# A change to a kernel

A Trainium2 kernel in raw Bass. Each change is traced through the code before it is run; then its result is given, and at the end why.

## The inputs

The reference program's inputs, by name, type and shape:

~~~text
x: float32 [2, 2048, 512]
ctx_768: float32 [2, 128, 384]
g_xattn: float32 [2]
g_ffn: float32 [2]
L0_xattn_Wq: float32 [512, 512]
L0_xattn_bq: float32 [512]
L0_xattn_Wkv: float32 [1024, 384]
L0_xattn_bkv: float32 [1024]
L0_xattn_Wo: float32 [512, 512]
L0_xattn_bo: float32 [512]
L0_ffn_w_router: float32 [512]
L0_ffn_W_qkv: float32 [1536, 512]
L0_ffn_W_out: float32 [512, 512]
L0_ffn_g1: float32 [512]
L0_ffn_g2: float32 [512]
L0_ffn_W1: float32 [1365, 512]
L0_ffn_W2: float32 [1365, 512]
L0_ffn_W3: float32 [512, 1365]
L1_xattn_Wq: float32 [512, 1024]
L1_xattn_Wk: float32 [384, 1024]
L1_xattn_Wv: float32 [384, 1024]
L1_xattn_Wo: float32 [1024, 512]
L1_xattn_bo: float32 [512]
L1_ffn_w1: float32 [2048, 512]
L1_ffn_conv_w: float32 [2048, 1, 3]
L1_ffn_conv_b: float32 [2048]
L1_ffn_w2: float32 [512, 2048]
~~~

## The kernel

This version passes the check below. Parts that the changes do not touch are left out, as marked.

~~~python
from contextlib import ExitStack, contextmanager
import numpy as np
import concourse.bass as bass
from concourse import mybir
ALU = mybir.AluOpType
ACT = mybir.ActivationFunctionType
AX = mybir.AxisListType
F32 = mybir.dt.float32
F32R = mybir.dt.float32r
BF16 = mybir.dt.bfloat16
I8 = mybir.dt.int8
I32 = mybir.dt.int32
P = 128
NB = 2
S = 2048
D = 512
KD = D // P
CTX = 128
DC = 384
KC = DC // P
H = 16
TILE = 512
# ... lines 23 to 25 left out
HG = 4
GROUPS = H // HG
CAP = 256
HALVES = CAP // P
SEL = NB * CAP
# ... lines 31 to 33 left out
MC = DH2 // P
# ... lines 35 to 42 left out
    def sem(name):
        handles.append(nc.alloc_semaphore(name=prefix + name))
        return handles[-1]
# ... lines 46 to 48 left out
def need(eng, sem, value):
    if not (isinstance(value, int) and value <= 0):
        eng.wait_ge(sem, value)
# ... lines 52 to 71 left out
def constants(nc, ctx, io):
    c = {}
    def sb(name, shape, dt):
        c[name] = ctx.enter_context(nc.sbuf_tensor(name, shape, dt))
        return c[name]
    ident, identb = sb("ident", [P, P], F32), sb("identb", [P, P], BF16)
    ones = sb("ones", [P, P], F32)
    pick = sb("pick", [P, HG, P], BF16)
    half = sb("minus_half", [P, SUB], F32)
    graw, gates = sb("gates_raw", [P, 4], F32), sb("gates", [P, 4], F32)
    made, loaded = ctx.enter_context(nc.semaphore("const_made")), ctx.enter_context(nc.semaphore("gates_loaded"))
# ... lines 83 to 85 left out
        def _(sp):
            for n, name in enumerate(("g_xattn", "g_ffn")):
                sp.dma_start(graw[:, 2 * n:2 * n + 2],
                             io[name].rearrange("(a n) -> a n", a=1).to_broadcast([P, 2])).then_inc(loaded, 16)
# ... lines 90 to 106 left out
        def _(act):
            act.wait_ge(loaded, 32)
            act.activation(gates[:, :], graw[:, :], ACT.Tanh).then_inc(tanhs, 1)
    return c
def context_tensors(nc, ctx, L):
    sb = lambda n, s, d: ctx.enter_context(nc.sbuf_tensor(L["name"] + n, s, d))
    kh, kl = (sb(n, [P, L["inner"] // P, NB, CTX], F32R) for n in ("k_high", "k_low"))
    return kh, kl, sb("V", [P, NB, L["inner"]], F32)
class ContextStage:
    def __init__(self, nc, ctx, sem, io, L, kept_tensors, banks, side=None):
        sb = lambda n, s: ctx.enter_context(nc.sbuf_tensor(L["name"] + n, s, F32, side=side))
        inner, MT = L["inner"], L["inner"] // P
        self.io, self.L, self.banks = io, L, banks
        self.kh, self.kl, self.V = kept_tensors
        self.cT, self.wk, self.wv = sb("ctxT", [P, KC, NB * CTX]), sb("wk", [P, KC, inner]), sb("wv", [P, KC, inner])
        self.kT = sb("kT", [P, MT, NB, CTX])
        if L["bias"]:
            self.bk, self.bv = sb("bk", [P, MT]), sb("bv", [P, inner])
        self.loaded, self.made, self.kept_k, self.kept_v, self.high, self.low = (
            sem("kv_" + n) for n in ("loaded", "made", "kept_k", "kept_v", "high", "low"))
# ... lines 127 to 129 left out
        rows = lambda x: x.rearrange("(k p) n -> p k n", p=P)
        io, L = self.io, self.L
# ... lines 132 to 140 left out
    def multiply(self, pe, tiles=None):
# ... lines 142 to 155 left out
    def keep_k(self, act, tiles=None):
# ... lines 157 to 173 left out
    def keep_v(self, act, parts=None):
# ... lines 175 to 183 left out
NC = S // P
def chosen_tensors(nc, ctx):
    sb = lambda n, s, d=F32: ctx.enter_context(nc.sbuf_tensor("S_" + n, s, d, side="right"))
# ... lines 187 to 193 left out
def narrow_attention(nc, io, cst, L, chosen):
    dh, inner = L["dh"], L["inner"]
    QT = inner // P
    name = L["name"]
    scale = float(dh) ** -0.5
# ... lines 199 to 202 left out
    with stage_semaphores(nc, name) as sem, ExitStack() as ctx, ExitStack() as main:
        sb = lambda n, s, d=F32: main.enter_context(nc.sbuf_tensor(name + n, s, d))
# ... lines 205 to 212 left out
        tok, one = keep("tok", [P, CHUNKS, 2], BF16), keep("one", [P, 1], BF16)
# ... lines 214 to 219 left out
        kh, kl, V = context_tensors(nc, main, L)
        wqh, wql = sb("wq_high", [P, KD, inner], F32R), sb("wq_low", [P, KD, inner], F32R)
        bq, bo = sb("bq", [P, QT]), sb("bo", [P, D])
        X = sb("x", [P, SUB, D])
        xt = [sb(f"xT{i}", [P, KD, P]) for i in range(2)]
        xh, xl = sb("xT_high", [P, KD, TILE], F32R), sb("xT_low", [P, KD, TILE], F32R)
        qh, ql = sb("q_high", [P, QT, TILE], F32R), sb("q_low", [P, QT, TILE], F32R)
        oT = [sb("oT0", [P, QT, TILE]), oT_last]
        wq = oT_last[:, :, :].rearrange("p q n -> p (q n)").rearrange("p (k n) -> p k n", k=KD)
        pr = sb("probs", [P, HG, TILE])
        rz = sb("rz", [P, TILE])
        stats, mv = sb("stats", [P, SUB, BN]), sb("mv", [P, SUB, 2])
        var, rstd = sb("var", [P, SUB]), sb("rstd", [P, SUB])
        mx = sb("mx", [P, SUB, HG])
        m2 = sb("m2", [P, SUB, P], BF16)
        mT = sb("mT", [P, TILE], BF16)
# ... lines 236 to 244 left out
        OB = ctx.enter_context(nc.psum_tensor(name + "OB", [P, TILE], F32))
        ZB = ctx.enter_context(nc.psum_tensor(name + "ZB", [P, TILE], F32))
# ... lines 247 to 252 left out
        w_in, b_in, k_in = sem("w_in"), sem("b_in"), sem("rank_consts_in")
# ... lines 254 to 256 left out
        wo_ok, bo_ok, m2z = sem("wo_scaled"), sem("bo_scaled"), sem("m2_zeroed")
# ... lines 258 to 260 left out
        m_mm, m_mx, m_hi, m_lo, m_tr, m_te = (sem(n) for n in (
            "m_scores", "m_max", "m_hi", "m_lo", "m_transposed", "mT_ready"))
        s_mm, s_ex = sem("s_made"), sem("probs_ready")
        z_mm, pv, z_r, o_ok = sem("z_made"), sem("pv_made"), sem("rz_ready"), sem("oT_ready")
# ... lines 265 to 272 left out
        part, ranked, hots, found, id_kept, id_ok = (sem(n) for n in (
# ... lines 274 to 320 left out
        def normalise(act, s):
            q = chunk_at(s, ROUTE)
            if q is not None:
# ... lines 324 to 328 left out
                act.activation(N2[n % 2][:, c, :], R[n % 2][:, c, :], ACT.Identity, bias=shift[:, c:c + 1],
                               scale=rstd2[:, c:c + 1]).then_inc(p_xn, 1)
        def add_gated(act, s):
            q = chunk_at(s, ROUTE)
            if q is not None:
                (n, c), k = divmod(q, SUB), q + 1
                act.wait_ge(p_sh, 3 * k)
                act.wait_ge(p_xn, k)
                act.wait_ge(p_st, k)
                act.activation(R[n % 2][:, c, :], R[n % 2][:, c, :], ACT.Identity, bias=offset[:, c:c + 1],
                               scale=gain[:, c:c + 1]).then_inc(p_done, 1)
# ... lines 340 to 445 left out
        def choose(dve, s):
            for b in range(NB):
                cols, end = slice(b * NC, (b + 1) * NC), NC * (b + 1)
# ... lines 449 to 474 left out
        block = main.enter_context(nc.Block())
        @block.sync
        def _(sp):
            rows = lambda x: x.rearrange("(k p) n -> p k n", p=P)
# ... lines 479 to 503 left out
        def _(pool):
# ... lines 505 to 510 left out
            def low_x(n, c):
                pool.wait_ge(x_hi, SUB * n + c + 1)
                pool.tensor_tensor(xl[:, :, c * P:(c + 1) * P], xt[c % 2][:, :, :], xh[:, :, c * P:(c + 1) * P].bitcast(F32),
                                   ALU.subtract).then_inc(x_lo, 1)
# ... lines 515 to 543 left out
        def _(act):
            def keep_xT(n, c):
                act.wait_ge(x_tr, SUB * n + c + 1)
                need(act, x_lo, SUB * n + c - 1)
                act.activation(xt[c % 2][:, :, :], TX[:, :, :], ACT.Copy).then_inc(x_te, 1)
# ... lines 549 to 551 left out
                act.activation(xh[:, :, c * P:(c + 1) * P], xt[c % 2][:, :, :], ACT.Copy).then_inc(x_hi, 1)
            def keep_mT(k):
                act.wait_ge(m_tr, k + 1)
                act.activation(mT[:, :], mps, ACT.Copy).then_inc(m_te, 1)
            def keep_q(n, m, bank=PJ):
                act.wait_ge(q_mm, QT * n + m + 1)
                act.activation(qh[:, m, :], bank[:, :], ACT.Identity, bias=bq[:, m:m + 1]).then_inc(q_hi, 1)
            def guess_rz(k):
                need(act, o_ok, k - 1)
                act.wait_ge(z_mm, k)
                act.activation(rz[:, :], ZB[:, :], ACT.Ln).then_inc(z_ln, 1)
                act.wait_ge(z_ln, k)
                act.activation(rz[:, :], rz[:, :], ACT.Exp, scale=-1.0).then_inc(z_ex, 1)
# ... lines 565 to 567 left out
            act.wait_ge(w_in, 32)
            for k in range(KD):
                act.activation(wqh[:, k, :], wq[:, k, :], ACT.Copy).then_inc(wq_hi, 1)
# ... lines 571 to 577 left out
            for k in range(QT):
                act.activation(wo[:, k, :], wo[:, k, :], ACT.Copy, scale=tg).then_inc(wo_ok, 1)
            keep_mT(0)
            for s in range(SLOTS):
                n, j = divmod(s, GROUPS)
                last = n == STEPS - 1
                for g in range(HG):
                    act.wait_ge(s_mm, HG * s + g + 1)
                    act.activation(pr[:, g, :], SC[:, g, :], ACT.Exp, scale=scale).then_inc(s_ex, 1)
                if not last:
                    keep_q(n + 1, j)
                guess_rz(s + 1)
                normalise(act, s)
                turn_x = j == GROUPS - 1 and n + 2 < STEPS
                if turn_x:
                    keep_xT(n + 2, 0)
                    keep_xT(n + 2, 1)
                if s + 1 < SLOTS:
                    keep_mT(s + 1)
# ... lines 597 to 606 stand in the diff
            def transpose_x(n, c):
                pe.wait_ge(ln_x, SUB * n + c + 1)
                need(pe, x_te, SUB * n + c)
                if c == 0:
                    need(pe, fin, SUB * (n - 3) + SUB - 1)
                for k in range(KD):
                    mm = pe.transpose(TX[:, k, :], X[:, c, k * P:(k + 1) * P], ident[:, :])
                mm.then_inc(x_tr, 1)
            def project_q(n, m, bank=PJ, banks=1):
                pe.wait_ge(x_hi, SUB * (n + 1))
                pe.wait_ge(x_lo, SUB * (n + 1))
                need(pe, q_ev, QT * n + m + 1 - banks)
                for k in range(KD):
                    for w, x in ((wqh, xh), (wql, xh), (wqh, xl)):
                        mm = pe.matmul(bank[:, :], w[:, k, m * P:(m + 1) * P], x[:, k, :],
                                       start=k == 0 and x is xh and w is wqh, stop=k == KD - 1 and x is xl)
                mm.then_inc(q_mm, 1)
            def scores_for_max(s):
                n, j = divmod(s, GROUPS)
                pe.wait_ge(q_ev, s + 1)
                for c in range(SUB):
                    toks = slice(c * P, (c + 1) * P)
                    for g, f in heads_of():
                        mm = pe.matmul(SC[:, g, toks], qh[f, j, toks], kh[f, j, n // LAPS, :], start=True, stop=True)
                mm.then_inc(m_mm, 1)
            def turn_maxima(k):
                pe.wait_ge(m_lo, k + 1)
                for c in range(SUB):
                    mm = pe.transpose(mps[:, c * P:(c + 1) * P], m2[:, c, :], cst["identb"][:, :])
                mm.then_inc(m_tr, 1)
            def weigh(s):
                n, j = divmod(s, GROUPS)
                for g in range(HG):
                    v = (HG * j + g) * dh
                    mm = pe.matmul(OB[g * PV:(g + 1) * PV, :], V[:, n // LAPS, v:v + PV], pr[:, g, :],
                                   start=True, stop=True)
                mm.then_inc(pv, 1)
            def rank_free(s):
                need(pe, row_kept, s - ROW + 1)
                need(pe, sum_kept, sum(summed_at(i) is not None for i in range(s + 1)))
# ... lines 647 to 657 left out
            pe.wait_ge(stage.low, 1)
            scores_for_max(0)
            turn_maxima(0)
            for s in range(SLOTS):
# ... lines 662 to 664 left out
                pe.wait_ge(m_te, s + 1)
# ... lines 666 to 669 left out
                for g, f in heads_of():
                    pe.matmul(SC[:, g, :], cst["pick"][f, g, :], mT[f, :], start=False, stop=True).then_inc(s_mm, 1)
# ... lines 672 to 675 left out
                pe.wait_ge(s_ex, HG * (s + 1))
# ... lines 677 to 712 left out
        def _(dve):
# ... lines 714 to 743 left out
            def maxima(k):
                dve.wait_ge(m_mm, k + 1)
                dve.tensor_reduce(mx[:, :, :], SC[:, :, :].rearrange("p g (c x) -> p c g x", x=CTX),
                                  AX.X, ALU.max).then_inc(m_mx, 1)
                dve.wait_ge(m_mx, k + 1)
                need(dve, m_tr, k)
                m = by_slot(m2[:, :, :])
                dve.tensor_copy(m[:, :, :, 0], mx[:, :, :]).then_inc(m_hi, 1)
                dve.wait_ge(m_hi, k + 1)
                dve.tensor_tensor(m[:, :, :, 1], mx[:, :, :], m[:, :, :, 0], ALU.subtract).then_inc(m_lo, 1)
            def divide(s):
                dve.wait_ge(pv, s + 1)
                dve.tensor_tensor(oT[s // GROUPS % 2][:, s % GROUPS, :], OB[:, :], rz[:, :], ALU.mult).then_inc(o_ok, 1)
# ... lines 757 to 791 left out
                def _(sp):
                    stage.load(sp)
                    prefetch(sp)
                    for n in (STEPS - 2, STEPS - 1):
                        store(sp, n)
                    for par in range(2):
                        sp.wait_ge(stored[par], 32 * LAPS)
                @block.gpsimd
                def _(pool):
                    for c in range(SUB):
                        post_scales(pool, STEPS - 1, c)
                    gather(pool, 1)
                    pool.wait_ge(chosen["got"], 16 * 2 * NB * HALVES)
# ... lines 805 to 835 left out
                def _(dve):
                    for s in range(SLOTS, VIRTUAL):
                        add_out(dve, s)
                        score(dve, s)
                        compare(dve, s)
                        choose(dve, s)
                    stage.low_k(dve)
        spare_banks = [SC[:, HG - 1, :], TXF, PJ[:, :]]
        yield finish, spare_banks
def wide_attention(nc, io, cst, L, context=None):
    dh, inner = L["dh"], L["inner"]
    QT = inner // P
# ... lines 848 to 850 left out
    scale = float(dh) ** -0.5
    tg = cst["gates"][:, L["gate"]:L["gate"] + 1]
    with stage_semaphores(nc, name) as sem, ExitStack() as ctx:
        sb = lambda n, s, d=F32: ctx.enter_context(nc.sbuf_tensor(name + n, s, d))
        kh, kl, V = context or context_tensors(nc, ctx, L)
        RING, OT = 2 * QG, QT // QG
# ... lines 857 to 859 left out
        X = sb("x", [P, SUB, D])
# ... lines 861 to 863 left out
        qh, ql = sb("q_high", [P, RING, TILE], F32R), sb("q_low", [P, RING, TILE], F32R)
# ... lines 865 to 868 left out
        oT = sb("oT", [P, 2, 2, OT, TILE], F32R)
        oh, ol = [oT[:, i, 0, :, :] for i in range(2)], [oT[:, i, 1, :, :] for i in range(2)]
        of = sb("o", [P, TILE]) if QG == 1 else None
        pr = sb("probs", [P, HG, TILE])
        rz = sb("rz", [P, TILE])
        stats, mv = sb("stats", [P, SUB, BN]), sb("mv", [P, SUB, 2])
        var, rstd = sb("var", [P, SUB]), sb("rstd", [P, SUB])
        mx = sb("mx", [P, SUB, HG])
        m2 = sb("m2", [P, SUB, P], BF16)
        mT = sb("mT", [P, TILE], BF16)
# ... lines 879 to 899 left out
        OB = ctx.enter_context(nc.psum_tensor(name + "OB", [P, TILE], F32))
        ZB = ctx.enter_context(nc.psum_tensor(name + "ZB", [P, TILE], F32))
# ... lines 902 to 905 left out
        w_in, b_in = sem("w_in"), sem("b_in")
# ... lines 907 to 910 left out
        wo_sc, wo_hi, wo_lo, bo_ok, m2z = (sem(n) for n in ("wo_scaled", "wo_high", "wo_low", "bo_scaled", "m2_zeroed"))
# ... lines 912 to 914 left out
        m_mm, m_mx, m_hi, m_lo, m_tr, m_te = (sem(n) for n in (
            "m_scores", "m_max", "m_hi", "m_lo", "m_transposed", "mT_ready"))
        s_mm, s_ex = sem("s_made"), sem("probs_ready")
        z_mm, pv, z_r = sem("z_made"), sem("pv_made"), sem("rz_ready")
        o_ok, o_hi, o_lo = sem("o_divided"), sem("oT_high"), sem("oT_low")
# ... lines 920 to 943 left out
        block = ctx.enter_context(nc.Block())
# ... lines 945 to 1075 left out
            def keep_mT(k):
                act.wait_ge(m_tr, k + 1)
                act.activation(mT[:, :], mps, ACT.Copy).then_inc(m_te, 1)
# ... lines 1079 to 1156 left out
        def _(pe):
# ... lines 1158 to 1182 left out
            def scores_for_max(n, par, j):
                pe.wait_ge(q_ev, QT * n + QG * (j + 1))
                for t in range(QG):
                    i = QG * j + t
                    for c in range(SUB):
                        toks = slice(c * P, (c + 1) * P)
                        for g, f in heads_of(t):
                            mm = pe.matmul(SC[:, g, toks], qh[f, i % RING, toks], kh[f, i, par, :], start=True, stop=True)
                mm.then_inc(m_mm, 1)
            def turn_maxima(k):
                pe.wait_ge(m_lo, k + 1)
                for c in range(SUB):
                    mm = pe.transpose(mps[:, c * P:(c + 1) * P], m2[:, c, :], cst["identb"][:, :])
                mm.then_inc(m_tr, 1)
            def weigh(n, par, j, t):
                if t:
                    pe.wait_ge(o_lo, QT * n + QG * j + t)
                elif QG > 1:
                    need(pe, o_lo, QT * n + QG * j)
                for g in range(HG):
                    v = (HG * j + g) * dh + t * PV
                    mm = pe.matmul(OB[g * PV:(g + 1) * PV, :], V[:, par, v:v + PV], pr[:, g, :],
                                   start=True, stop=True)
                mm.then_inc(pv, 1)
# ... lines 1207 to 1218 left out
            def step(lap, par):
                n = 2 * lap + par
                first = isinstance(lap, int) and n == 0
                last = is_last(lap, par, 1)
                for j in range(GROUPS):
# ... lines 1224 to 1235 left out
                    units = [] if first and j < 2 or first and QG == 1 else out_units(lap, par, j)
# ... lines 1237 to 1306 left out
        def _(dve):
# ... lines 1308 to 1388 left out
            def maxima(k):
                dve.wait_ge(m_mm, k + 1)
                dve.tensor_reduce(mx[:, :, :], SC[:, :, :].rearrange("p g (c x) -> p c g x", x=CTX),
                                  AX.X, ALU.max).then_inc(m_mx, 1)
                dve.wait_ge(m_mx, k + 1)
                need(dve, m_tr, k)
                m = by_slot(m2[:, :, :])
                dve.tensor_copy(m[:, :, :, :, 0], by_head(mx[:, :, :])).then_inc(m_hi, 1)
                dve.wait_ge(m_hi, k + 1)
                dve.tensor_tensor(m[:, :, :, :, 1], by_head(mx[:, :, :]), m[:, :, :, :, 0], ALU.subtract).then_inc(m_lo, 1)
            def divide(n, par, j, t):
                dve.wait_ge(pv, QT * n + QG * j + t + 1)
                if QG == 1 and j == 0:
                    need(dve, w_mm, UNITS * (n - 1))
                if QG > 1 and t == 0 and j % 2 == 0:
                    need(dve, w_mm, UNITS * n - SUB if j == 0 else UNITS * n)
                if QG == 1:
                    need(dve, o_lo, QT * n + j)
                dve.tensor_tensor(of[:, :] if QG == 1 else OB[:, :], OB[:, :], rz[:, :], ALU.mult).then_inc(o_ok, 1)
# ... lines 1408 to 1420 left out
            def step(lap, par):
                n = 2 * lap + par
                first = isinstance(lap, int) and n == 0
# ... lines 1424 to 1468 left out
def layout(a):
    a = {k: np.asarray(v) for k, v in a.items()}
    c = np.ascontiguousarray
    kv = a["L0_xattn_Wkv"].reshape(H, 2, 32, DC)
# ... lines 1473 to 1487 left out
WP = 16
WH = WP // 2
WW = DH2 * D // P // WH
def weight_buffers(nc, ctx, sem, mean):
    sb = lambda n, s, d=F32: ctx.enter_context(nc.sbuf_tensor("W_" + n, s, d))
    return {"raw": [sb(f"raw{i}", [P, WW]) for i in range(2)], "whole": [sb(f"whole{i}", [P, WW], BF16) for i in range(2)],
            "tot": sb("tot", [P, WP]), "sums": sb("sums", [P, 2]), "inv": sb("inv", [P, 2]), "mean": mean,
            "magic": sb("magic", [P, 1]),
            "loaded": [sem(f"w_loaded{i}") for i in range(2)], "stored": [sem(f"w_stored{i}") for i in range(2)],
            **{n: sem("w_" + n) for n in ("summed", "spread", "folded", "means", "inverse", "rounded", "capped",
                                          "ready", "magic_ok")}}
def load_piece(sp, io, wb, i):
    w, j = wb["raw"][i % 2][:, :], i % WH
    if i < WH:
        parts = DH2 // WW
        source = io["w1T"].rearrange("(k p) n -> p k n", p=P)[:, j // parts, j % parts * WW:(j % parts + 1) * WW]
# ... lines 1504 to 1508 left out
def measure_piece(act, wb, i):
    act.wait_ge(wb["loaded"][i % 2], 16 * (i // 2 + 1))
    need(act, wb["summed"], i - 1)
    act.activation(wb["whole"][i % 2][:, :], wb["raw"][i % 2][:, :], ACT.Abs, accum_out=wb["tot"][:, i:i + 1])\
       .then_inc(wb["summed"], 1)
def weight_means(dve, wb, spread):
    dve.wait_ge(wb["spread"], 1)
    dve.tensor_reduce(wb["sums"][:, :], spread.rearrange("p (w q) -> p w q", w=2), AX.X, ALU.add)\
# ... lines 1517 to 1522 left out
def round_piece(act, wb, i):
    act.wait_ge(wb["loaded"][i % 2], 16 * (WH + i // 2 + 1))
    act.activation(wb["raw"][i % 2][:, :], wb["raw"][i % 2][:, :], ACT.Identity, bias=wb["magic"][:, :],
                   scale=wb["inv"][:, i // WH:i // WH + 1]).then_inc(wb["rounded"], 1)
def cap_piece(dve, wb, i):
    raw = wb["raw"][i % 2][:, :]
    dve.wait_ge(wb["rounded"], i + 1)
    dve.tensor_scalar(raw, raw, ROUND, 1.0, ALU.subtract, ALU.min).then_inc(wb["capped"], 1)
    dve.wait_ge(wb["capped"], i + 1)
    if i >= 2:
        dve.wait_ge(wb["stored"][i % 2], 16 * (i // 2))
    dve.tensor_scalar(wb["whole"][i % 2][:, :], raw, -1.0, None, ALU.max).then_inc(wb["ready"], 1)
def store_piece(sp, io, wb, i):
    sp.wait_ge(wb["ready"], i + 1)
    sp.dma_start(io["w1b_d" if i < WH else "w2b_d"][:, i % WH * WW:(i % WH + 1) * WW], wb["whole"][i % 2][:, :])\
      .then_inc(wb["stored"][i % 2], 16)
def choice_layer(nc, io, cst, context, mean, chosen, narrow, finish, banks):
    NS = NB * HALVES
    HD = D // H
    QT = D // P
    scale = float(HD) ** -0.5
    tgf = cst["gates"][:, 2:3]
# ... lines 1545 to 1551 stand in the diff
        def prefetch(sp):
            rows = lambda x: x.rearrange("(k p) n -> p k n", p=P)
            for n, g in enumerate(("g1", "g2")):
                sp.dma_start(gf[:, n, :], io[g].rearrange("(a n) -> a n", a=1).to_broadcast([P, D])).then_inc(w_in, 16)
            sp.dma_start(maskf[:, :, :], io["c_masks"]).then_inc(w_in, 16)
            sp.dma_start(wqkv[:, :, :], rows(io["WqkvT"])).then_inc(w_in, 16)
            sp.dma_start(wout[:, :, :], rows(io["WoutT"])).then_inc(later_in, 16)
        with ExitStack() as early:
# ... lines 1560 to 1567 stand in the diff
        wb = weight_buffers(nc, ctx, sem, mean)
        def norm_dve(dve, x, g, tag, stat, ve, sc, out):
            for n in range(NS):
                dve.tensor_tensor_reduce(hn[:, n, :], x[:, n, :], x[:, n, :], 1.0, 0.0, ALU.mult, ALU.add,
                                         ss[:, n:n + 1]).then_inc(stat, 1)
            dve.wait_ge(stat, NS)
            dve.tensor_scalar(ss[:, :], ss[:, :], 1.0 / D, RMS_EPS, ALU.mult, ALU.add).then_inc(ve, 1)
            dve.wait_ge(sc, 1)
            for n in range(NS):
                dve.scalar_tensor_tensor(out=hn[:, n, :], in0=x[:, n, :], scalar=rs[:, n:n + 1], in1=gf[:, g, :],
                                         op0=ALU.mult, op1=ALU.mult).then_inc(out, 1)
        def norm_pool(pool, ve, sc):
            pool.wait_ge(ve, 1)
            pool.tensor_tensor(rs[:, :], ss[:, :], cst["minus_half"][:, 0:NS], ALU.pow).then_inc(sc, 1)
        def transpose_pe(pe, out, turned):
            pe.wait_ge(out, NS)
            for k in range(KD):
# ... lines 1585 to 1656 stand in the diff
                for i in range(WP):
# ... lines 1658 to 1767 stand in the diff
        stat, ve, sc, out, turned, kept = (sem("3" + n) for n in ("stat", "var", "rstd", "normed", "turned", "hT"))
        with nc.Block() as block:
            @block.sync
            def _(sp):
                full = (MF - 1) * P
                sp.dma_start(w3[:, 0:MF - 1, :], io["W3T"][0:full, :].rearrange("(k p) n -> p k n", p=P))\
                  .then_inc(w3_in, 16)
                sp.dma_start(w3[0:DFF - full, MF - 1, :], io["W3T"][full:DFF, :]).then_inc(w3_in, 16)
                for i in range(2):
                    load_piece(sp, io, wb, i)
            @block.tensor
            def _(pe):
                pe.matmul(PS[:, 0, 0:WP], cst["ones"][:, :], wb["tot"][:, :], start=True, stop=True)\
                  .then_inc(wb["spread"], 1)
                pe.wait_ge(later_in, 48)
                for n in range(NS):
                    for k in range(KD):
                        mm = pe.matmul(PS[:, 4 + n, :], hT[:, k, n * P:(n + 1) * P], wout[:, k, :],
                                       start=k == 0, stop=k == KD - 1)
                    mm.then_inc(made, 1)
                transpose_pe(pe, out, turned)
            @block.vector
            def _(dve):
                weight_means(dve, wb, PS[:, 0, 0:WP])
                for n in range(NS):
                    dve.wait_ge(made, n + 1)
                    dve.tensor_tensor(xs[:, n, :], PS[:, 4 + n, :], xs[:, n, :], ALU.add).then_inc(added, 1)
                    dve.scalar_tensor_tensor(out=base[:, n, :], in0=PS[:, 4 + n, :], scalar=tgf, in1=base[:, n, :],
                                             op0=ALU.mult, op1=ALU.add).then_inc(based, 1)
                dve.wait_ge(added, NS)
                norm_dve(dve, xs, 1, "3", stat, ve, sc, out)
            @block.gpsimd
            def _(pool):
                norm_pool(pool, ve, sc)
                pool.memset(wb["magic"][:, :], ROUND).then_inc(wb["magic_ok"], 1)
            @block.scalar
            def _(act):
                for k in range(KD):
                    act.wait_ge(turned, k + 1)
                    act.activation(hT[:, k, :], PS[:, k, :], ACT.Copy).then_inc(kept, 1)
        made1, made2, silu, gated, made3, summed, put = (sem("4" + n) for n in (
            "gate_made", "up_made", "silu", "gated", "down_made", "summed", "scattered"))
        with ExitStack() as c4:
            sg = c4.enter_context(nc.sbuf_tensor("C_silu", [P, 2, SEL], F32))
            with nc.Block() as block:
                @block.sync
                def _(sp):
                    for i in range(WP):
                        store_piece(sp, io, wb, i)
                        if i + 2 < WP:
                            load_piece(sp, io, wb, i + 2)
                    for i in range(2):
                        sp.wait_ge(wb["stored"][i], 16 * WP // 2)
# ... lines 1821 to 1840 left out
                def _(act):
                    for m in range(MF):
                        w = min(P, DFF - m * P)
                        act.wait_ge(made1, m + 1)
                        if m >= 2:
                            act.wait_ge(gated, m - 1)
                        act.activation(sg[0:w, m % 2, :], PS[0:w, m % 2, :], ACT.Silu).then_inc(silu, 1)
                        for i in range(m * WP // MF, (m + 1) * WP // MF):
                            round_piece(act, wb, i)
# ... lines 1850 to 1864 left out
                def _(pool):
                    for n in range(NS):
                        pool.wait_ge(summed, n + 1)
                        pool.indirect_dma_start(io["x1_d"], bass.IndirectOffsetOnAxis(ap=idx[:, n:n + 1], axis=0),
                                                base[:, n, :], None).then_inc(put, 16)
                    pool.wait_ge(put, 16 * NS)
# ... lines 1871 to 1881 left out
def ternary_layer(nc, io, cst, mean):
    tg = cst["gates"][:, 3:4]
    with stage_semaphores(nc, "E_") as sem, ExitStack() as ctx:
        sb = lambda n, s, d=F32: ctx.enter_context(nc.sbuf_tensor("E_" + n, s, d))
# ... lines 1886 to 1893 left out
        rsq, rsh, hh = sb("rs_q", [2 * STEPS, 1]), sb("rs_halo", [P, 2 * STEPS]), sb("hh", [P, MC, 2 * STEPS])
# ... lines 1895 to 1917 left out
        sp_mm, q8, qb, o_mm, o_ok = sem("ru_spread"), sem("y_int8"), sem("y_bf16"), sem("out_made"), sem("out_added")
# ... lines 1919 to 1926 left out
        block = ctx.enter_context(nc.Block())
# ... lines 1928 to 1971 left out
        def _(pe):
            identb, ident = cst["identb"], cst["ident"]
# ... lines 1974 to 2072 left out
        def _(act):
# ... lines 2074 to 2076 left out
            def to_bf16(n, c):
                act.wait_ge(q8, SUB * n + c + 1)
                need(act, o_mm, SUB * (n - 1) + c + 1)
                toks = slice(c * P, (c + 1) * P)
                act.activation(yb[:, :, toks], y8[:, :, toks], ACT.Copy).then_inc(qb, 1)
            def products(n, p):
# ... lines 2083 to 2085 left out
                act.activation(U[i % 2][:, 1, :], hs[i % NBUF][:, 1, 1:TILE + 1], ACT.Copy,
                               scale=cw[:, 2 * p + 1, 1:2]).then_inc(co, 1)
# ... lines 2088 to 2090 left out
                act.activation(Y[n % 2][:, 2 * p, :], hs[i % NBUF][:, 0, 0:TILE], ACT.Copy,
                               scale=cw[:, 2 * p, 0:1]).then_inc(tl, 1)
# ... lines 2093 to 2201 left out
        cst = constants(nc, ctx, io)
# ... lines 2203 to 2205 left out
        finish, banks = narrow.enter_context(narrow_attention(nc, io, cst, LAYER0, chosen))
# ... lines 2207 to 2216 left out
    arrays, io = {}, {}
# ... lines 2218 to 2220 left out
        io[name] = nc.dram_tensor(f"in_{name}", a.shape, mybir.dt.from_np(a.dtype), kind="ExternalInput").ap()
# ... lines 2222 to 2224 left out
        io[name] = nc.dram_tensor(name, shape, dt, kind="Internal").ap()
# ... lines 2226 to 2229 left out
~~~

## The check

Each version is built for the chip and then run in the instruction-level simulator with its race detector on. The run must end, and the outputs must be finite and agree with the reference within bounds. A version can fail by a data race, a semaphore race, a deadlock, NaN or inf, wrong values, a read of memory that it has not written, or a refusal by the build. The simulator fills memory that was never written with NaN and refuses most reads of bytes that still belong to an earlier tile. The race detector takes semaphore waits and drains, with what follows from them, as order. Queue order serves between TensorE's matmuls and transposes, except in the row-tile case below; on another engine it does not order a compute instruction's write after an earlier compute instruction's read, whatever the distance. It also counts as data races, when nothing orders them, two engines on one PSUM bank and 32-partition quadrant, reads included; two matmuls from different row tiles of one tiling mode into one bank and quadrant; and two Pool instructions in which different Q7 cores both read or both write the same 16 partitions, the cores being counted from each operand's start partition. A wait on an engine's compute instruction covers its earlier compute instructions. Most reads of SBUF or PSUM bytes last written under another tensor's name are refused, padding included.

## Change 1, to the kernel above

~~~diff
--- before.py
+++ after.py
@@ -597,10 +597,10 @@
                 keep_row(act, s)
                 keep_sums(act, s)
                 keep_found(act, s)
-                add_gated(act, s)
                 if turn_x:
                     keep_xT(n + 2, 2)
                     keep_xT(n + 2, 3)
+                add_gated(act, s)
         @block.tensor
         def _(pe):
             ident = cst["ident"]
@@ -1545,7 +1545,9 @@
     with stage_semaphores(nc, "C_") as sem, ExitStack() as ctx:
         sb = lambda n, s, d=F32: ctx.enter_context(nc.sbuf_tensor("C_" + n, s, d))
         idx, xs, base = (chosen[n] for n in ("idx", "xs", "base"))
-        wqkv, wout = sb("wqkv", [P, KD, 3 * D]), sb("wout", [P, KD, D])
+        with ExitStack() as raw:
+            wqkv = raw.enter_context(nc.sbuf_tensor("C_wqkv", [P, KD, 3 * D], F32))
+        wl, wout = sb("wqkv_low", [P, KD, 3 * D], F32R), sb("wout", [P, KD, D])
         gf = sb("g_rows", [P, 2, D])
         maskf, mask = sb("maskf", [P, 2, P]), sb("mask", [P, 2, P], BF16)
         w_in, later_in = sem("weights_in"), sem("later_weights_in")
@@ -1560,8 +1562,13 @@
             stage = ContextStage(nc, early, sem, io, LAYER1, context, banks)
             finish(stage, prefetch)
         narrow.close()
+        with ExitStack() as split:
+            wh = split.enter_context(nc.sbuf_tensor("C_wqkv_high", [P, KD, 3 * D], F32R))
         w1, w2 = sb("w1", [P, KD, DFF]), sb("w2", [P, KD, DFF])
-        hn, hT = sb("hn", [P, NS, D]), sb("hT", [P, KD, SEL])
+        hn = sb("hn", [P, NS, D])
+        with ExitStack() as split:
+            hh = split.enter_context(nc.sbuf_tensor("C_hT_high", [P, KD, SEL], F32R))
+        hT = sb("hT", [P, KD, SEL])
         ss, rs = sb("ss", [P, NS]), sb("rs", [P, NS])
         PS = ctx.enter_context(nc.psum_tensor("C_PS", [P, 8, TILE], F32))
         w3_in = sem("w3_in")
@@ -1585,72 +1592,95 @@
                 for n in range(NS):
                     mm = pe.transpose(PS[:, k, n * P:(n + 1) * P], hn[:, n, k * P:(k + 1) * P], cst["ident"][:, :])
                 mm.then_inc(turned, 1)
-        stat, ve, sc, out, turned, kept = (sem("1" + n) for n in ("stat", "var", "rstd", "normed", "turned", "hT"))
-        made, ev, q_low, kz_zero = sem("qkv_made"), sem("qkv_kept"), sem("q_low"), sem("kz_zeroed")
+        stat, ve, sc, out, turned, h_hi, h_lo = (sem("1" + n) for n in (
+            "stat", "var", "rstd", "normed", "turned", "hT_high", "hT_low"))
+        made, ev, low, w_hi, w_lo = (sem("qkv_" + n) for n in ("made", "kept", "low", "w_high", "w_low"))
         attn = ctx.enter_context(ExitStack())
         sb2 = lambda n, s, d=F32: attn.enter_context(nc.sbuf_tensor("C_" + n, s, d))
-        qh, ql = sb2("q_high", [P, QT, SEL], F32R), sb2("q_low", [P, QT, SEL], F32R)
-        kv = sb2("kv", [P, 2 * QT, SEL])
-        kT, V = kv[:, 0:QT, :], kv[:, QT:2 * QT, :]
-        kzh, kzl = ([sb2(f"kz_{n}{i}", [P, HG, CAP], F32R) for i in range(2)] for n in ("high", "low"))
+        qkh, qkl = sb2("qk_high", [P, 2 * QT, SEL], F32R), sb2("qk_low", [P, 2 * QT, SEL], F32R)
+        V = sb2("v", [P, NS, D])
+        with ExitStack() as split:
+            hl = split.enter_context(nc.sbuf_tensor("C_hT_low", [P, KD, SEL], F32R))
+        parts = [(slice(0, KD), slice(m * P, (m + 1) * P)) for m in range(2 * QT)]
+        parts += [(slice(k, k + 1), slice(2 * D, 3 * D)) for k in range(KD)]
+        parts_after = lambda n: [n + 2] if n + 2 < 2 * QT else range(2 * n - 4, 2 * n - 2) if n < 2 * QT else ()
+        parts_for = lambda n: n + 1 if n < 2 * QT else len(parts)
         with nc.Block() as block:
-            @block.sync
-            def _(sp):
-                for w, n in ((w1, "W1T"), (w2, "W2T")):
-                    sp.dma_start(w[:, :, :], io[n].rearrange("(k p) n -> p k n", p=P)).then_inc(later_in, 16)
             @block.vector
             def _(dve):
+                def low_w(i):
+                    k, cols = parts[i]
+                    dve.wait_ge(w_hi, i + 1)
+                    dve.tensor_tensor(wl[:, k, cols], wqkv[:, k, cols], wh[:, k, cols].bitcast(F32), ALU.subtract)\
+                       .then_inc(w_lo, 1)
+                def low_qk(n):
+                    dve.wait_ge(ev, n + 1)
+                    dve.tensor_tensor(qkl[:, n, :], PS[:, n % 8, :], qkh[:, n, :].bitcast(F32), ALU.subtract)\
+                       .then_inc(low, 1)
                 dve.wait_ge(w_in, 16 * 4)
                 norm_dve(dve, xs, 0, "1", stat, ve, sc, out)
+                for i in range(2):
+                    low_w(i)
                 dve.tensor_copy(mask[:, :, :], maskf[:, :, :]).then_inc(ve, 1)
-                for n in range(QT):
-                    dve.wait_ge(ev, n + 1)
-                    dve.tensor_tensor(ql[:, n, :], PS[:, n, :], qh[:, n, :].bitcast(F32), ALU.subtract)\
-                       .then_inc(q_low, 1)
+                for k in range(KD):
+                    dve.wait_ge(h_hi, k + 1)
+                    dve.tensor_tensor(hl[:, k, :], PS[:, k, :], hh[:, k, :].bitcast(F32), ALU.subtract).then_inc(h_lo, 1)
+                for n in range(2 * QT):
+                    for i in parts_after(n):
+                        low_w(i)
+                    low_qk(n)
             @block.gpsimd
             def _(pool):
                 norm_pool(pool, ve, sc)
-                for part in (*kzh, *kzl):
-                    pool.memset(part[:, :, :].bitcast(F32), 0.0).then_inc(kz_zero, 1)
             @block.tensor
             def _(pe):
                 pe.wait_ge(w_in, 16 * 4)
                 transpose_pe(pe, out, turned)
                 for n in range(3 * QT):
-                    pe.wait_ge(kept, KD)
+                    pe.wait_ge(h_lo, KD)
+                    pe.wait_ge(w_lo, parts_for(n))
                     if n >= 8:
                         pe.wait_ge(ev, n - 7)
-                        pe.wait_ge(q_low, min(n - 7, QT))
+                        pe.wait_ge(low, n - 7)
+                    c = n - 2 * QT
+                    cols = slice(n * P, (n + 1) * P) if c < 0 else slice(2 * D, 3 * D)
                     for k in range(KD):
-                        if n < 2 * QT:
-                            mm = pe.matmul(PS[:, n % 8, :], wqkv[:, k, n * P:(n + 1) * P], hT[:, k, :],
-                                           start=k == 0, stop=k == KD - 1)
-                        else:
-                            c = n - 2 * QT
-                            mm = pe.matmul(PS[:, n % 8, :], hT[:, k, c * P:(c + 1) * P], wqkv[:, k, 2 * D:3 * D],
-                                           start=k == 0, stop=k == KD - 1)
+                        for t, (w, h) in enumerate(((wh[:, k, cols], hh), (wl[:, k, cols], hh), (wh[:, k, cols], hl))):
+                            x = h[:, k, :] if c < 0 else h[:, k, c * P:(c + 1) * P]
+                            w, x = (w, x) if c < 0 else (x, w)
+                            mm = pe.matmul(PS[:, n % 8, :], w, x, start=(k, t) == (0, 0), stop=(k, t) == (KD - 1, 2))
                     mm.then_inc(made, 1)
             @block.scalar
             def _(act):
+                def high_w(i):
+                    k, cols = parts[i]
+                    act.activation(wh[:, k, cols], wqkv[:, k, cols], ACT.Copy).then_inc(w_hi, 1)
+                act.wait_ge(w_in, 16 * 4)
+                for i in range(2):
+                    high_w(i)
                 for k in range(KD):
                     act.wait_ge(turned, k + 1)
-                    act.activation(hT[:, k, :], PS[:, k, :], ACT.Copy).then_inc(kept, 1)
+                    act.activation(hh[:, k, :], PS[:, k, :], ACT.Copy).then_inc(h_hi, 1)
                 for n in range(3 * QT):
+                    for i in parts_after(n):
+                        high_w(i)
                     act.wait_ge(made, n + 1)
-                    out = qh[:, n, :] if n < QT else kv[:, n - QT, :]
-                    act.activation(out, PS[:, n % 8, :], ACT.Copy).then_inc(ev, 1)
+                    act.activation(qkh[:, n, :] if n < 2 * QT else V[:, n - 2 * QT, :], PS[:, n % 8, :], ACT.Copy)\
+                       .then_inc(ev, 1)
         units = [(b, j) for b in range(NB) for j in range(QT)]
         W = CAP + P
         oT = hT
         mx, m2 = sb2("mx", [P, HALVES, HG]), sb2("m2", [P, HALVES, P], BF16)
-        mT, pr, rz = sb2("mT", [P, CAP], BF16), sb2("pr", [P, HG, W]), sb2("rz", [P, CAP])
-        names = ("kz_high", "kz_low", "m_scores", "m_max", "m_hi", "m_lo", "m_turned", "mT_ready", "s_made", "probs",
-                 "pv", "rz", "oT", "m2_zeroed")
-        kz_h, kz_l, m_mm, m_mx, m_hi, m_lo, m_tr, m_te, s_mm, s_ex, pv, z_r, o_ok, m2z = (sem("2" + n) for n in names)
-        OB, ZB, MB = PS[:, 4, 0:CAP], PS[:, 4, CAP:2 * CAP], 5
+        mT, rz = sb2("mT", [P, CAP], BF16), sb2("rz", [P, CAP])
+        pr = [sb2(f"pr{i}", [P, HG, W]) for i in range(2)]
+        names = ("m_scores", "m_max", "m_hi", "m_lo", "m_turned", "mT_ready", "s_made", "probs", "pv", "rz", "oT", "m2_zeroed")
+        m_mm, m_mx, m_hi, m_lo, m_tr, m_te, s_mm, s_ex, pv, z_r, o_ok, m2z = (sem("2" + n) for n in names)
+        OB, ZB, MB, LAST = PS[:, HG, 0:CAP], PS[:, HG, CAP:2 * CAP], HG + 1, HG - 1
         mps = PS[:, MB, 0:CAP // 2].bitcast(BF16)
         up, lo = mask[:, 0, :], mask[:, 1, :]
         rows = lambda g: slice(g * HD, (g + 1) * HD)
+        keys = lambda k, g, j, b, h: k[rows(g), QT + j, b * CAP + h.start:b * CAP + h.stop]
+        first, second, both = slice(0, P), slice(P, CAP), slice(0, CAP)
         with nc.Block() as block:
             @block.sync
             def _(sp):
@@ -1658,110 +1688,120 @@
                     if i >= 2:
                         sp.wait_ge(wb["summed"], i - 1)
                     load_piece(sp, io, wb, i)
+                    if i == 3:
+                        for w, n in ((w1, "W1T"), (w2, "W2T")):
+                            sp.dma_start(w[:, :, :], io[n].rearrange("(k p) n -> p k n", p=P)).then_inc(later_in, 16)
             @block.tensor
             def _(pe):
                 identb = cst["identb"]
                 def scores_for_max(n):
                     b, j = units[n]
-                    q, k = qh[:, j, b * CAP:(b + 1) * CAP], kzh[n % 2]
-                    pe.wait_ge(kz_h, HG * (n + 1))
-                    pe.matmul(PS[:, MB, :].rearrange("p (g x) -> p g x", g=HG), q[:, 0:P], k[:, :, 0:P],
-                              start=True, stop=False)
-                    for g in range(HG):
-                        pe.matmul(PS[:, MB, g * P:(g + 1) * P], identb[:, :], up, start=False, stop=g == HG - 1)
-                    for i in range(2):
-                        pe.matmul(PS[:, MB + 1 + i, :], q[:, P:CAP], k[:, 2 * i:2 * i + 2, :].rearrange("p g x -> p (g x)"),
-                                  start=True, stop=False)
-                        for g in range(2):
-                            mm = pe.matmul(PS[:, MB + 1 + i, g * CAP + P:(g + 1) * CAP], identb[:, :], up,
-                                           start=False, stop=g == 1)
+                    asks = lambda g, h: qkh[rows(g), j, b * CAP + h.start:b * CAP + h.stop]
+                    def ask(g, bank, cols, asked, known, masked):
+                        pe.matmul(PS[:, MB + bank, cols], asks(g, asked), keys(qkh, g, j, b, known), start=True, stop=not masked)
+                    def hide(bank, cols):
+                        return pe.matmul(PS[:, MB + bank, cols], identb[:, :], up, start=False, stop=True)
+                    for g in range(LAST):
+                        ask(g, g, slice(0, P), first, first, True)
+                    for g in range(LAST):
+                        hide(g, slice(0, P))
+                    for g in range(LAST):
+                        ask(g, g, slice(P, W), second, both, True)
+                    for g in range(LAST):
+                        hide(g, slice(CAP, W))
+                    for bank, (asked, known) in enumerate(((first, first), (second, first), (second, second))):
+                        ask(LAST, bank, slice(W, W + P), asked, known, bank != 1)
+                        if bank != 1:
+                            mm = hide(bank, slice(W, W + P))
                     mm.then_inc(m_mm, 1)
-                scores_for_max(0)
-                for n, (b, j) in enumerate(units):
-                    k = (kzh[n % 2], kzl[n % 2])
-                    toks = slice(b * CAP, (b + 1) * CAP)
-                    late = slice(b * CAP + P, (b + 1) * CAP)
+                def turn_maxima(n):
                     pe.wait_ge(m_lo, n + 1)
                     for h in range(HALVES):
                         mm = pe.transpose(mps[:, h * P:(h + 1) * P], m2[:, h, :], identb[:, :])
                     mm.then_inc(m_tr, 1)
+                def scores(n):
+                    b, j = units[n]
                     pe.wait_ge(m_te, n + 1)
-                    pe.wait_ge(kz_l, HG * (n + 1))
                     need(pe, s_ex, HG * n)
-                    for g in range(HG):
-                        for kp, qp, start in ((k[0], qh, True), (k[1], qh, False), (k[0], ql, False)):
-                            pe.matmul(PS[:, g, 0:CAP], kp[:, g, 0:P], qp[:, j, toks], start=start, stop=False)
-                        pe.matmul(PS[:, g, 0:CAP], cst["pick"][:, g, :], mT[:, :], start=False, stop=False)
-                        pe.matmul(PS[:, g, 0:P], identb[:, :], lo, start=False, stop=True)
-                        for kp, qp, start in ((k[0], qh, True), (k[1], qh, False), (k[0], ql, False)):
-                            pe.matmul(PS[:, g, CAP:W], kp[:, g, P:CAP], qp[:, j, late], start=start, stop=False)
-                        pe.matmul(PS[:, g, CAP:W], cst["pick"][:, g, :], mT[:, P:CAP], start=False, stop=False)
-                        pe.matmul(PS[:, g, CAP:W], identb[:, :], lo, start=False, stop=True).then_inc(s_mm, 1)
-                    if n + 1 < len(units):
-                        scores_for_max(n + 1)
+                    for cols, h, asked in ((slice(0, CAP), first, both), (slice(CAP, W), second, second)):
+                        for kp, qp, start in ((qkh, qkh, True), (qkl, qkh, False), (qkh, qkl, False)):
+                            for g in range(HG):
+                                pe.matmul(PS[:, g, cols], keys(kp, g, j, b, h),
+                                          qp[rows(g), j, b * CAP + asked.start:b * CAP + asked.stop], start=start, stop=False)
+                        for g in range(HG):
+                            pe.matmul(PS[:, g, cols], cst["pick"][rows(g), g, :], mT[rows(g), asked], start=False, stop=False)
+                        for g in range(HG):
+                            mm = pe.matmul(PS[:, g, cols.start:cols.start + P], identb[:, :], lo, start=False, stop=True)
+                            if h is second:
+                                mm.then_inc(s_mm, 1)
+                def weigh(n):
+                    b, j = units[n]
                     pe.wait_ge(s_ex, HG * (n + 1))
                     need(pe, o_ok, n)
+                    p = pr[n % 2]
                     for out, lhs in ((ZB, lambda f, h: cst["ones"][:, 0:HD]), (OB, lambda f, h: V[:, b * HALVES + h, f])):
                         for g in range(HG):
                             f = slice((j * HG + g) * HD, (j * HG + g + 1) * HD)
-                            pe.matmul(out[rows(g), :], lhs(f, 0), pr[:, g, 0:CAP], start=True, stop=True)
-                            mm = pe.matmul(out[rows(g), P:CAP], lhs(f, 1), pr[:, g, CAP:W], start=False, stop=True,
+                            pe.matmul(out[rows(g), :], lhs(f, 0), p[:, g, 0:CAP], start=True, stop=True)
+                            mm = pe.matmul(out[rows(g), P:CAP], lhs(f, 1), p[:, g, CAP:W], start=False, stop=True,
                                            skip_group_check=True)
                     mm.then_inc(pv, 1)
+                scores_for_max(0)
+                turn_maxima(0)
+                for n in range(len(units)):
+                    scores(n)
+                    if n + 1 < len(units):
+                        scores_for_max(n + 1)
+                    if n:
+                        weigh(n - 1)
+                    if n + 1 < len(units):
+                        turn_maxima(n + 1)
+                weigh(len(units) - 1)
             @block.scalar
             def _(act):
-                def split_k(n):
-                    b, j = units[n]
-                    for g in range(HG):
-                        act.activation(kzh[n % 2][rows(g), g, :], kT[rows(g), j, b * CAP:(b + 1) * CAP], ACT.Copy)\
-                           .then_inc(kz_h, 1)
-                split_k(0)
-                split_k(1)
-                for n in range(len(units)):
+                def keep_mT(n):
                     act.wait_ge(m_tr, n + 1)
                     act.activation(mT[:, :], mps, ACT.Copy).then_inc(m_te, 1)
+                keep_mT(0)
+                for n in range(len(units)):
                     for g in range(HG):
                         act.wait_ge(s_mm, HG * n + g + 1)
-                        need(act, pv, n)
-                        act.activation(pr[:, g, :], PS[:, g, 0:W], ACT.Exp, scale=scale).then_inc(s_ex, 1)
-                    if n + 2 < len(units):
-                        split_k(n + 2)
-                    for i in range(n * WP // len(units), (n + 1) * WP // len(units)):
+                        need(act, pv, n - 1)
+                        act.activation(pr[n % 2][:, g, :], PS[:, g, 0:W], ACT.Exp, scale=scale).then_inc(s_ex, 1)
+                    for i in range(2 * n, 2 * n + 2):
+                        if i % 2 and n + 1 < len(units):
+                            keep_mT(n + 1)
                         measure_piece(act, wb, i)
-            @block.gpsimd
-            def _(pool):
-                for n, (b, j) in enumerate(units):
-                    if n >= 2:
-                        pool.wait_ge(s_mm, HG * (n - 1))
-                    for g in range(HG):
-                        pool.wait_ge(kz_h, HG * n + g + 1)
-                        need(pool, kz_l, HG * n + g)
-                        pool.tensor_tensor(kzl[n % 2][rows(g), g, :], kT[rows(g), j, b * CAP:(b + 1) * CAP],
-                                           kzh[n % 2][rows(g), g, :].bitcast(F32), ALU.subtract).then_inc(kz_l, 1)
             @block.vector
             def _(dve):
                 def maxima(n):
                     dve.wait_ge(m_mm, n + 1)
-                    dve.tensor_reduce(mx[:, 0, :], PS[:, MB, :].rearrange("p (g x) -> p g x", g=HG), AX.X, ALU.max)\
-                       .then_inc(m_mx, 1)
-                    dve.tensor_reduce(mx[:, 1, :], PS[:, MB + 1:MB + 3, :].rearrange("p i (g x) -> p (i g) x", x=CAP),
-                                      AX.X, ALU.max).then_inc(m_mx, 1)
-                    dve.wait_ge(m_mx, 2 * n + 2)
+                    banks = PS[:, MB:MB + LAST, :]
+                    dve.tensor_reduce(mx[:, 0, 0:LAST], banks[:, :, 0:P], AX.X, ALU.max).then_inc(m_mx, 1)
+                    dve.tensor_reduce(mx[:, 1, 0:LAST], banks[:, :, P:W], AX.X, ALU.max).then_inc(m_mx, 1)
+                    dve.tensor_reduce(mx[:, 0, LAST:HG], banks[:, 0, W:W + P], AX.X, ALU.max).then_inc(m_mx, 1)
+                    dve.tensor_reduce(mx[:, 1, LAST:HG], banks[:, 1:LAST, W:W + P], AX.XY, ALU.max).then_inc(m_mx, 1)
+                    dve.wait_ge(m_mx, 4 * (n + 1))
                     need(dve, m_tr, n)
                     d = m2[:, :, :].rearrange("p h (g x) -> p h g x", g=HG)
                     dve.tensor_copy(d[:, :, :, 0], mx[:, :, :]).then_inc(m_hi, 1)
                     dve.wait_ge(m_hi, n + 1)
                     dve.tensor_tensor(d[:, :, :, 1], mx[:, :, :], d[:, :, :, 0], ALU.subtract).then_inc(m_lo, 1)
-                dve.memset(m2[:, :, :], 0.0).then_inc(m2z, 1)
-                dve.wait_ge(m2z, 1)
-                maxima(0)
-                for n, (b, j) in enumerate(units):
-                    if n + 1 < len(units):
-                        maxima(n + 1)
+                def divide(n):
+                    b, j = units[n]
                     dve.wait_ge(pv, n + 1)
                     dve.reciprocal(rz[:, :], ZB).then_inc(z_r, 1)
                     dve.wait_ge(z_r, n + 1)
                     dve.tensor_tensor(oT[:, j, b * CAP:(b + 1) * CAP], OB, rz[:, :], ALU.mult).then_inc(o_ok, 1)
+                dve.memset(m2[:, :, :], 0.0).then_inc(m2z, 1)
+                dve.wait_ge(m2z, 1)
+                maxima(0)
+                for n in range(len(units)):
+                    if n + 1 < len(units):
+                        maxima(n + 1)
+                    if n:
+                        divide(n - 1)
+                divide(len(units) - 1)
         attn.close()
         w3, gT = sb("w3", [P, MF, D]), sb("gated_rows", [P, MF, SEL])
         made, added, based = sem("o_made"), sem("o_added"), sem("o_based")
~~~

### Trace

1. Hunks in order.
 - Narrow ACT loop: `add_gated(act, s)` moves behind `keep_xT(n + 2, 2)` and `(n + 2, 3)`.
 - `wqkv` is released at once and `wl` (F32R, same shape) follows it. `wh` precedes `w1, w2`, `hh` precedes `hT`, and `hl` precedes `mx, m2, mT, rz, pr`.
 - First block: the qkv product becomes three F32R terms, with semaphores h_hi, h_lo, w_hi, w_lo, low. The w1/w2 DMAs leave it.
 - Second block: zero-padded keys go; 32-row operands of `qkh/qkl` come; `pr` is doubled; score maxima are laid out over banks 5 to 7; PE, ACT and DVE loops are reordered; the Pool part goes; the w1/w2 loads arrive at `i == 3`.

2. `add_gated`: does the later place starve anything? It waits p_sh, p_xn and p_st, and increments p_done. The moved-over calls wait `x_tr` and `x_lo`. `x_tr` comes from `transpose_x`, waiting `ln_x`, `x_te` and `fin`; `x_lo` comes from `low_x`, waiting `x_hi`. No printed wait among these names p_done. `keep_xT(n + 2, 0)` and `1` already preceded it. The slot order on PE, Pool and DVE is left out, so a cycle through p_done cannot be excluded, nor is one shown.

3. `wl` over `wqkv`: both take 4·1536·4 = 24576 bytes. `prefetch` fills wqkv under its own name, and both readers start after `w_in` 64. `low_w(i)` waits `w_hi` i+1, so ACT has read part i of wqkv. It then reads wqkv part i and writes the same elements as wl, element onto element. Parts 0..7 are column blocks over all k, and parts 8..11 are single k with columns 1024..1535; they are disjoint and cover everything. Every wl byte that PE reads is therefore written as wl first, under `pe.wait_ge(w_lo, parts_for(n))`.

4. Part counts. `parts_after(0)` = [2], `(5)` = [7], `(6)` = 8,9, `(7)` = 10,11, then empty; with the first two that is 12. ACT issues them in that order, each ahead of its `made` wait, and DVE follows. PE at n=0 needs w_lo 1, at n=7 needs 8, from n=8 needs 12. ACT trip 7 does high_w 10 and 11 before waiting made 8, and DVE trip 7 does low_w before `low_qk(7)`. No cycle arises.

5. First-block PSUM. ACT reads bank k into hh; DVE reads bank k after h_hi k+1 while ACT is on bank k+1. PE overwrites bank 0 only after h_lo 4. `low_qk(n)` waits ev n+1, after ACT's read. At n=8 PE writes bank 0 after ev 1 and low 1; at n=11 bank 3 after ev 4 and low 4. The start flag is (0,0) and stop is (3,2), so each bank holds one group. V lands in `V[:, 0..3, :]`, chunk b·2+h, as `weigh` indexes it.

6. Overlays across blocks. wh is overwritten by w1/w2 DMAs only in the second block; hh by `oT = hT` in divide; hl by the attention tiles. All PE reads of them stand in the preceding Block. hT is next read in the out projection, after all eight units write it. DFF's line is left out, but w1, w2 are later than wh in any case. The attention space shrinks: 16+16+8+12 KiB of big tensors against 8+8+16+16+6. `later_in` still totals 48: wout, w1, w2.

7. Row tiles in `scores_for_max`: does any bank take two row tiles unordered? HD = 32, so rows(g) is row tile g. Asks g=0..2 go to banks 5, 6, 7. `hide` is a full 128-row matmul on the same bank. The second asks use the same row tile in the same bank. Row tile 3 then enters banks 5, 6, 7, each last written by a full-row hide. The full-row mode shares rows with tile g before and tile 3 after, so queue order carries through it; the conflict the Trainium skill's PSUM page states concerns different row tiles. Bank 6's unmasked tile-3 write meets tile 1 of the next unit only after m_mm, DVE's maxima and m_lo. This is the riskiest layout, and hide closes it.

8. Accumulation there. Bank 5: start at 0:128, hide adds; start at 128:384 clears bits, not data, and hide adds at 256:384; start at 384:512, hide adds. Each earlier group is finished by then, as the PSUM page of the Trainium skill requires for two `first_mm` groups in a bank. Maxima: 0:128 and 128:384 for heads 0..2; bank 5 at 384 for head 3 early; banks 6 and 7 with AX.XY for head 3 late, giving [P,1]. Four increments per unit match `4 * (n + 1)`.

9. `scores(n)`: row tile g writes only bank g. The groups at 0:256 and 256:384 run key-high·q-high, key-low·q-high, key-high·q-low, pick, then lo on 0:128 and 256:384. `pick[rows(g), g, :]` meets mT rows 32g and 32g+1, where `d[..., 0]` and `d[..., 1]` put the maximum's halves. s_mm rises once per g, only on second, after which bank g has no further write; ACT reads bank g while PE writes bank g+1.

10. Semaphore run. n=0: sfm(0), maxima(0), m_lo 1, turn, keep_mT(0), m_te 1, scores(0), sfm(1); ACT exps to s_ex 4, measure 0, then keep_mT(1) waits m_tr 2. PE skips weigh and turns maxima 1 after m_lo 2 from DVE trip 0. n=4: scores waits m_te 5 and s_ex 16; sfm(5); weigh(3) waits s_ex 16 and o_ok 3, from divide(2) in DVE trip 3; turn(5). n=7: weigh(6), then weigh(7) and divide(7). measure_piece 2n waits loads whose summed waits are met by earlier pieces. No cycle.

11. Reuse hazards. mps in bank 5: scores(n) waits m_te n+1 before sfm(n+1) writes it. mT: rewritten after s_mm 4n+4, which covers the pick reads. pr[n%2]: waits pv n-1, so weigh(n-2) is done. mx: m_mm n+2 follows m_te n+1, m_tr, m_lo n+1, so the old read is ordered. m2: m_tr n. rz and bank 4: weigh(n) waits o_ok n. The removed Pool work leaves no wait on kz_h, kz_l or kz_zero.

12. Legality. F32R operands with 32 rows appear for queries and keys, their outputs start at partition 0, column limits stay at 512 fp32, and DVE takes one PSUM input each time.

13. Weighing: no fault follows from printed lines. The riskiest access is row tile 3 entering banks 5 to 7, closed by the hides between; the residual doubt is the left-out slot order around `add_gated`. The forecast is a pass.

Verdict before the run: it passes the check (chance of passing: 77 in 100).

### Result

The version failed with a data race.

~~~text
PsumBankConflict: PSUM bank conflict (core 0): PE WRITE(C_PS) and the earlier PE WRITE(C_PS) both use PSUM bank 5, partitions 0-31, and nothing orders them: the earlier instruction is PE instruction #2605 and engine PE is only synchronized with PE instructions through #2598. PSUM collision: two Tensor Engine matmuls from different row tiles (stationary operands at SBUF partitions 0 and 96, tiling mode 32x128) write the same PSUM bank quadrant (partitions 0-127 and 0-127) without ordering. The PE array runs different row tiles of one tiling mode concurrently; on trn2 this is NRT error 1004 (PSUM_COLLISION) at 4 or more fp32 columns per matmul and silently wrong sums at 1-2 columns.
Prior Instruction I-6564 :  PE Matmult out=[dt.float32@C_PS_set+2688:[[4096, 128], [1, 256]]] in=[dt.float32r@C_qk_high_set+2048:[[4096, 32], [1, 256]], dt.float32r@C_qk_high_set+128:[[4096, 32], [1, 128]]] start_tensor_calc=True stop_tensor_calc=False tile_size=(32, 128) tile_position=(0, 0) 
Current Instruction I-6570 :  PE Matmult out=[dt.float32@C_PS_set+2944:[[4096, 128], [1, 128]]] in=[dt.float32r@C_qk_high_set+395264:[[4096, 32], [1, 128]], dt.float32r@C_qk_high_set+393216:[[4096, 32], [1, 128]]] start_tensor_calc=True stop_tensor_calc=False tile_size=(32, 128) tile_position=(96, 0) 
~~~

## Trying a fix

Steps 7 and 13 single out the place but clear it wrongly. The message sets two PE writes to PSUM bank 5 against each other. The earlier is the second ask of head 0: offset 2688 = 5·512 + 128, 256 columns, row tile 0. The current one is the first ask of head `LAST`: 2944 = 5·512 + 384, row tile 96. Between them stand two asks and three `hide` products, yet PE has synchronized only through #2598, before #2605. A full-row product in the queue is no wait, so nothing that the check counts orders row tile 3 after row tile 0. The change's `ask(LAST, bank, ...)` set it off; banks 6 and 7 have the same slip with tiles 1 and 2. A repair can be a PE wait on completed work, or an explicit drain, before that loop. One wait on the last `hide` covers all three banks and keeps the layout. The next unit's asks already follow `m_lo`, and `scores` keeps each row tile in its own bank.

~~~diff
--- before.py
+++ after.py
@@ -1709,5 +1709,7 @@
                         ask(g, g, slice(P, W), second, both, True)
                     for g in range(LAST):
-                        hide(g, slice(CAP, W))
+                        mm = hide(g, slice(CAP, W))
+                    mm.then_inc(m_mm, 1)
+                    pe.wait_ge(m_mm, 2 * n + 1)
                     for bank, (asked, known) in enumerate(((first, first), (second, first), (second, second))):
                         ask(LAST, bank, slice(W, W + P), asked, known, bank != 1)
@@ -1776,5 +1778,5 @@
             def _(dve):
                 def maxima(n):
-                    dve.wait_ge(m_mm, n + 1)
+                    dve.wait_ge(m_mm, 2 * (n + 1))
                     banks = PS[:, MB:MB + LAST, :]
                     dve.tensor_reduce(mx[:, 0, 0:LAST], banks[:, :, 0:P], AX.X, ALU.max).then_inc(m_mx, 1)
~~~

The wait for `2 * n + 1` covers every ask and `hide` of heads 0 to 2, so row tile 3 enters banks 5 to 7 after them. `m_mm` now rises twice per unit, and `maxima` waits for `2 * (n + 1)`, the last `hide`. PE waits only for its own issued work, so no cycle arises, and later increments follow the counted ones. No space is added. The main risk is a fault later in the second block, hidden so far by this stop. Chance of passing: 86 in 100.

The patched version passed the check.

The pass confirms that a completed PE wait before the tile-3 asks removes the refusal, and that no fault hidden behind it fails the check; the patched version was not run on a chip. The patch cures the fault that the check reports. It gives up any overlap that the tile-3 asks may have had with the products queued before them. The increment could instead sit on the second ask of head 2, since a wait on it covers the asks of heads 0 and 1 too; that place is untested.

## Why change 1 failed

By the check's rule, queue order serves between TensorE's matmuls and transposes, except between different row tiles of one tiling mode that write one bank and quadrant. The refusal shows that a full-row `hide` between two row tiles adds no order that the check counts. Before the change, `scores_for_max` used full-row zero-padded keys, so no two row tiles met in banks 5 to 7.

On a chip, different row tiles of one tiling mode in one bank and quadrant at once raise error 1004 at 4 or more fp32 columns per matmul, by the Trainium skill's PSUM page and the message. Whether a full-row matmul between them keeps them apart is settled by neither; not run.

The trace in hindsight. The forecast of a pass was wrong. Step 7 named the exact pair and closed it with "The full-row mode shares rows with tile g before and tile 3 after, so queue order carries through it". That chaining was assumed: the check's sentence excepts such row tiles from queue order and offers no such bridge, and the rule that step 7 itself cites leaves synchronisation between row tiles to software. Step 13 repeated the closure.

The printed code would have shown the gap: the failing `scores_for_max` contains no wait at all. Step 9 saw the safe layout, one bank per row tile, in `scores`.

Step 7's other claim, that the next unit's tile 1 is ordered through `m_mm` and `m_lo`, holds, and the patched version keeps that chain with `m_mm` counted twice per unit. The counts of steps 4, 8 and 10 hold for the failing version.

To carry over. When matmuls are cut to 32-row operands, list the row tiles that write each PSUM bank and quadrant, and require order by a semaphore wait or a drain, direct or by what follows from one, between two different ones of one tiling mode. The check does not count a full-row matmul in between as that order.
